# A change to a kernel

A Trainium2 kernel in raw Bass. Each change is traced through the code before it is run; then its result is given, and at the end why.

## The inputs

From the reference program:

~~~python
kernel_name = 'mk_gnn_resnorm_d4_gnn_r8_1d918b'
~~~

The reference program's inputs, by name, type and shape:

~~~text
x: float32 [12500, 64]
src: int32 [200000]
dst: int32 [200000]
edge_attr_32: float32 [200000, 32]
edge_type_16: int32 [200000]
L0_gnn_W1: float32 [64, 256]
L0_gnn_b1: float32 [256]
L0_gnn_W2: float32 [256, 64]
L0_gnn_b2: float32 [64]
L1_gnn_mW1: float32 [160, 128]
L1_gnn_mb1: float32 [128]
L1_gnn_mW2: float32 [128, 64]
L1_gnn_mb2: float32 [64]
L1_gnn_uW1: float32 [128, 128]
L1_gnn_ub1: float32 [128]
L1_gnn_uW2: float32 [128, 64]
L1_gnn_ub2: float32 [64]
L2_gnn_Wl1: float32 [64, 128]
L2_gnn_Wr1: float32 [64, 128]
L2_gnn_b1: float32 [128]
L2_gnn_gamma1: float32 [128]
L2_gnn_beta1: float32 [128]
L2_gnn_Wl2: float32 [128, 64]
L2_gnn_Wr2: float32 [128, 64]
L2_gnn_b2: float32 [64]
L3_gnn_weight: float32 [16, 64, 64]
~~~

## The kernel

This version passes the check below. Parts that the changes do not touch are left out, as marked.

~~~python
from contextlib import ExitStack
import concourse.bass as bass
from concourse import mybir
from concourse.alu_op_type import AluOpType as ALU
F32 = mybir.dt.float32
I32 = mybir.dt.int32
I16 = mybir.dt.int16
ACT = mybir.ActivationFunctionType
AX = mybir.AxisListType
N = 12500
E = 200000
D = 64
H = 128
DE = 32
R = 16
P = 128
GROUP = 8
SUPER = GROUP * P
SLOTS = 4
AHEAD = SLOTS * GROUP
SUPERS = -(-E // (SUPER * SLOTS)) * SLOTS
TURNS = SUPERS // SLOTS
CHUNKS = SUPERS * GROUP
FILLED = -(-E // P)
UNIT = 250
HALF = UNIT // 2
UNITS = N // UNIT
WIN = P - DE
NPAD = N + P + 44
LAYERS = 5
LN_EPS = 1e-5
# ... lines 32 to 55 stand in the diff
    with ctx:
        def sb(name, shape, dt=F32):
            return ctx.enter_context(nc.sbuf_tensor(name, shape, dt))
        def sem(name):
            return ctx.enter_context(nc.semaphore(name))
        def dram(name, shape, dt=F32):
            return nc.dram_tensor(name, shape, dt, kind="Internal").ap()
        near_tab = dram("near_tab", [NPAD, H])
        far_tab = dram("far_tab", [N, H])
        x2_tab = dram("x2_tab", [N, D])
        h_tab = dram("h_tab", [N, H])
        rel_tab = dram("rel_tab", [N * R, D])
        dst_rows = dram("dst_rows", [1, (SUPERS + 2) * SUPER], I16)
        X = sb("X", [P, 2 * UNITS, D + 1])
        AGG = sb("AGG", [P, NPAD])
        HT = sb("HT", [P, N])
# ... lines 72 to 74 left out
        DREL = sb("DREL", [P, SUPERS + 1, GROUP])
# ... lines 76 to 80 left out
        G = sb("G", [P, SLOTS, GROUP, P])
        OH = sb("OH", [P, 2, GROUP, WIN])
# ... lines 83 to 90 left out
        HID = HT[:, o:o + 2 * SUPER].rearrange("p (b e) -> p b e", b=2)
# ... lines 92 to 109 left out
        ONES = sb("ONES", [P, HALF])
        ZERO = sb("ZERO", [P, UNIT])
# ... lines 112 to 121 stand in the diff
        uw1b = sb("uw1b", [D, H])
        u1 = sb("u1", [D + 1, H])
        mu = sb("mu", [H, H])
        ub1c = sb("ub1c", [P, 1])
        uw2 = sb("uw2", [P, D])
        wl1 = sb("wl1", [D, H])
        wr1 = sb("wr1", [D, H])
        gam = sb("gam", [P, 1])
        bet = sb("bet", [P, 1])
        wl2 = sb("wl2", [P, D])
        wr2 = sb("wr2", [P, D])
        wrel = sb("wrel", [D, R * D])
# ... lines 134 to 139 stand in the diff
        HB = POS[:, 0:UNIT]
        Y = sb("Y", [P, 2, H])
# ... lines 142 to 149 left out
        STG = sb("STG", [P, 2, R * D])
# ... lines 151 to 156 left out
        BSC = sb("BSC", [P, 1])
        BSH = sb("BSH", [P, 1])
# ... lines 159 to 162 left out
        PH = [pb("PH0", [P, SUPER]), pb("PH1", [P, SUPER])]
        PAG = pb("PAG", [P, 512])
        CONST = pb("CONST", [P, 512])
        NA = pb("NA", [P, 512])
        NB = pb("NB", [P, 512])
# ... lines 168 to 170 left out
        CROW_P = CONST[:, P:P + H]
# ... lines 172 to 186 left out
        onehot_ready = sem("onehot_ready")
        summed = sem("summed")
        added = sem("added")
        act_go, dve_go = sem("act_go"), sem("dve_go")
# ... lines 191 to 197 left out
        mixed = sem("mixed")
        relu_done = sem("relu_done")
# ... lines 200 to 205 stand in the diff
        y_ready = [sem(f"y_ready{p}") for p in range(LAYERS)]
        var_ready = [sem(f"var_ready{p}") for p in range(LAYERS)]
        root_ready = [sem(f"root_ready{p}") for p in range(LAYERS)]
        x_new = [sem(f"x_new{p}") for p in range(LAYERS)]
        x_kept = [sem(f"x_kept{p}") for p in range(LAYERS)]
        flipped = [sem(f"flipped{p}") for p in range(LAYERS)]
        flip_copied = [sem(f"flip_copied{p}") for p in range(LAYERS)]
# ... lines 213 to 219 stand in the diff
        l2_flipped, l2_kept, l2_stats = sem("l2_flipped"), sem("l2_kept"), sem("l2_stats")
        bn_step, bn_var, bn_root, bn_ready = sem("bn_step"), sem("bn_var"), sem("bn_root"), sem("bn_ready")
        bn_rows = sem("bn_rows")
        bn_shifted, bn_relu = sem("bn_shifted"), sem("bn_relu")
        l3_hot, l3_products, l3_scaled = sem("l3_hot"), sem("l3_products"), sem("l3_scaled")
        l3_map, l3_map_copied = sem("l3_map"), sem("l3_map_copied")
# ... lines 226 to 232 stand in the diff
            (GROW[:, :], gamma.rearrange("h o -> o h").to_broadcast([P, H])),
            (ub1c[:, :], ub1), (uw2[:, :], uW2), (wl1[:, :], Wl1), (wr1[:, :], Wr1), (gam[:, :], gamma),
            (bet[:, :], beta), (wl2[:, :], Wl2), (wr2[:, :], Wr2), (wrel[:, :], Wrel),
# ... lines 236 to 238 left out
        def rows_of(tab, u):
            return tab[bass.ds(u * UNIT, UNIT), :].rearrange("(a p) c -> p a c", p=HALF)
# ... lines 241 to 249 left out
        def stage_of_turn(eng, turn_units, node, h):
            lo, hi = turn_units
            with eng.If(hi > lo):
                node(nc.s_assert_within(lo, 0, UNITS - 1), h)
                if h == SLOTS - 1:
                    second = eng.snap(lo + 1)
                    with eng.If(hi > second):
                        units(eng, second, hi, node)
        def units(eng, lo, hi, node):
            with eng.Fori(lo, hi) as u:
                for h in range(SLOTS):
# ... lines 261 to 267 stand in the diff
            return i * (16 * GROUP) + 16 * GROUP * (TURNS * p + 1)
        @block.sync
        def _(sp):
# ... lines 271 to 273 left out
            sp.dma_start(AGG[0:D, 0:N], xT).then_inc(loaded, 16)
# ... lines 275 to 278 left out
            sp.dma_start(near_tab[N:N + P, :], ZERO[:, 0:H]).then_inc(rows_out, 16)
            sp.dma_start(near_tab[N + P:NPAD, :], ZERO[0:NPAD - N - P, 0:H]).then_inc(rows_out, 16)
            sp.wait_ge(prep, ROWS_READY)
            sp.dma_start(dst_rows[0, 0:SUPERS * SUPER].rearrange("(p c) -> p c", p=P), DST16).then_inc(rows_out, 16)
            sp.dma_start(dst_rows[0, SUPERS * SUPER:].rearrange("(p c) -> p c", p=P),
                         ZERO[:, 0:GROUP].bitcast(I16)).then_inc(rows_out, 16)
# ... lines 285 to 319 left out
            with sp.If(regular < 1):
                stream(0, 0)
                stream(1, 1)
                with sp.Fori(0, TURNS) as i:
                    for h in range(SLOTS):
                        sp.wait_ge(pre_done, i * SLOTS + (h + 2))
                        sp.sem_inc(sp_go, 1)
                        stream(i * SLOTS + (h + 2), h % 2)
            sp.wait_ge(stored[4], all_stored(4))
        @block.gpsimd
        def _(pool):
# ... lines 331 to 337 left out
            def gathers(p, s):
                numbers = IDX3 if p == 4 else SRC
                h = s % SLOTS
                if p == 1:
# ... lines 342 to 348 stand in the diff
                        out=G[:, h, j, 0:tabs[p].shape[1]], out_offset=None, in_=tabs[p],
                        in_offset=bass.IndirectOffsetOnAxis(ap=numbers[:, c:c + 1], axis=0),
                    ).then_inc(gathered[h], 16 * (GROUP - j if j == filled - 1 else 1))
# ... lines 352 to 358 stand in the diff
                    pool.wait_ge(stored[2], all_stored(2))
                if p == 4:
                    pool.wait_ge(prep, TABLES_READY)
                    pool.wait_ge(stored[3], all_stored(3))
                for s in range(SUPERS):
                    gathers(p, s)
                    if p == 0 and s == 0:
                        pool.wait_ge(prep, SPANS_READY)
# ... lines 367 to 369 left out
        @block.scalar
# ... lines 371 to 386 stand in the diff
            def flip_copy(p, u):
                m = D + 1 if p == 1 else D
                act.wait_ge(flipped[p], u + 1)
                nc.scalar.activation(XT[0:m, :], PT[0:m, :], ACT.Copy).then_inc(flip_copied[p], 1)
            def tile_free(p, u):
                act.wait_ge(stored[p], u * STORE[p] + STORE[p])
# ... lines 393 to 399 stand in the diff
                        last = nc.scalar.activation(POS[:, a * UNIT:(a + 1) * UNIT], NA[:, a * UNIT:(a + 1) * UNIT],
                                                    ACT.Relu, bias=b1c[:, a:a + 1])
                    last.then_inc(l0_pos, 1)
                    act.wait_ge(l0_pos, u + 1)
                    nc.scalar.activation(NA[:, 0:2 * UNIT], NEG[:, :], ACT.Exp).then_inc(l0_exp, 1)
                if stage == 2:
                    root(0, u)
# ... lines 407 to 421 stand in the diff
                    act.wait_ge(l1_hidden, u + 1)
                    nc.scalar.activation(POS[:, 0:UNIT], NA[:, 0:UNIT], ACT.Relu, bias=ub1c[:, 0:1])\
                        .then_inc(l1_relu, 1)
                if stage == 3:
                    root(1, u)
                    act.wait_ge(x_new[1], u + 1)
# ... lines 428 to 434 stand in the diff
                    act.wait_ge(l2_products, u + 1)
                    for a in range(2):
                        last = nc.scalar.activation(Y2[0:HALF, a, :], NA[0:HALF, a * H:(a + 1) * H], ACT.Copy,
                                                    scale=IU[0:HALF, a:a + 1])
                    last.then_inc(l2_scaled, 1)
                    root(2, u)
                if stage == 3:
                    act.wait_ge(h_ready, u + 1)
                    act.dma_start(rows_of(h_tab, u), GH[0:HALF, :, :]).then_inc(stored[2], 16)
                    act.wait_ge(l2_flipped, u + 1)
                    act.sem_inc(act_go, 1)
# ... lines 446 to 454 stand in the diff
                        last = nc.scalar.activation(Y2[0:HALF, a, 0:D], NB[0:HALF, a * D:(a + 1) * D], ACT.Copy,
                                                    scale=IU[0:HALF, a:a + 1])
# ... lines 457 to 460 left out
                        root(3, u, 3, k)
# ... lines 462 to 479 stand in the diff
                    act.wait_ge(x_new[4], u + 1)
                    act.dma_start(rows_of(out, u), XS[0:HALF, :, :]).then_inc(stored[4], 16)
            def batch_norm_root():
                act.wait_ge(bn_var, 1)
                nc.scalar.activation(BT[:, 1:2], BT[:, 0:1], ACT.Sqrt).then_inc(bn_root, 1)
# ... lines 485 to 490 stand in the diff
            nc.scalar.copy(AGG[:, N:NPAD], ZERO[:, 0:NPAD - N]).then_inc(agg_zero, 1)
            act.wait_ge(loaded, ALL_LOADED)
            act.dma_start(X[0:HALF, :, 0:D], x.rearrange("(a p) c -> p a c", p=HALF)).then_inc(x_loaded, 16)
            act.wait_ge(prep, TABLES_READY)
            act.sem_inc(act_go, 1)
            act.wait_ge(x_loaded, 16)
            def straight():
                for p in range(LAYERS):
                    if p and p != 3:
                        act.wait_ge(x_kept[p - 1], UNITS)
                    if p == 3:
                        act.wait_ge(bn_ready, 1)
# ... lines 503 to 521 stand in the diff
                for p in range(LAYERS):
                    if p and p != 3:
                        act.wait_ge(x_kept[p - 1], UNITS)
                    if p == 2:
                        act.wait_ge(ef_in[1], 48 * (SUPERS // 2 + 1))
                    if p == 3:
                        act.wait_ge(bn_ready, 1)
                        act.wait_ge(stored[2], all_stored(2))
                    with act.Fori(0, TURNS) as i:
                        turn_units = units_of_turn(act, i)
                        for h in range(SLOTS):
                            if p == 1:
                                act.wait_ge(mixed, i * SLOTS + (SLOTS + h + 1))
                                nc.scalar.activation(HID[:, h % 2, :], HID[:, h % 2, :], ACT.Relu).then_inc(relu_done, 1)
                            if p == 3:
                                act.wait_ge(bn_shifted, i * SLOTS + (h + 1))
                                nc.scalar.activation(G[:, h, :, :], G[:, h, :, :], ACT.Relu).then_inc(bn_relu, 1)
                            if h == 0:
                                act.wait_ge(added, i * SLOTS + (SUPERS * p + 2))
                                act.sem_inc(act_go, 1)
# ... lines 542 to 553 left out
        def _(dve):
            step = [0]
            def link(ins):
                step[0] += 1
# ... lines 558 to 564 stand in the diff
            link(nc.vector.tensor_copy(DF, DI))
            DFv = DF.rearrange("p (s j) -> p s j", j=GROUP)
            link(nc.vector.tensor_reduce(MM[:, 0:SUPERS], DFv, AX.X, ALU.max))
            link(nc.vector.tensor_reduce(MR[:, 0:SUPERS], DFv, AX.X, ALU.min))
# ... lines 569 to 625 left out
            def one_hot(b, d):
                return nc.vector.tensor_tensor(OH[:, b, :, :], IOTA_P.unsqueeze(1).to_broadcast([P, GROUP, WIN]),
                                               d.unsqueeze(2).to_broadcast([P, GROUP, WIN]), ALU.is_equal)
# ... lines 629 to 648 left out
            def add_window(m, at):
                dst = AGG[0:m, bass.ds(at, WIN)]
# ... lines 651 to 707 left out
            def layer_norm(p, u, run, n=1, k=0):
# ... lines 709 to 722 left out
                if p < 4:
                    dve.wait_ge(x_new[p], u + 1)
                    move(X[0:HALF, bass.ds(u * 2, 2), 0:D], XS[0:HALF, :, :]).then_inc(x_kept[p], 1)
# ... lines 726 to 735 left out
            def node0(u, stage):
                if stage == 1:
                    run, done = steps_of(0, u)
                    dve.wait_ge(l0_hidden, u + 1)
                    for a_ in range(2):
                        last = nc.vector.tensor_scalar(NEG[:, a_ * UNIT:(a_ + 1) * UNIT],
                                                       NA[:, a_ * UNIT:(a_ + 1) * UNIT],
# ... lines 743 to 748 stand in the diff
                    move(INV[0:HALF, bass.ds(u * 2, 2)], SS[0:HALF, :])
                    dve.wait_ge(l0_pos, u + 1)
                    dve.wait_ge(l0_exp, u + 1)
                    nc.vector.scalar_tensor_tensor(NEG[:, :], NA[:, 0:2 * UNIT], -1.0, POS[:, :], ALU.add, ALU.add)\
                      .then_inc(l0_elu, 1)
                if stage == 2:
                    run, done = steps_of(0, u, 2)
                    dve.wait_ge(y_ready[0], u + 1)
                    run(nc.vector.tensor_tensor(Y[0:HALF, :, 0:D], halves(NB[0:HALF, 0:2 * D]), XU[0:HALF, :, 0:D],
                                                ALU.add))
                    layer_norm(0, u, run)
                    done()
            def node1(u, stage):
                if stage == 3:
                    run, done = steps_of(1, u)
                    dve.wait_ge(y_ready[1], u + 1)
                    run(nc.vector.tensor_tensor(Y[0:HALF, :, 0:D], halves(NB[0:HALF, 0:2 * D]), XU[0:HALF, :, 0:D],
                                                ALU.add))
                    layer_norm(1, u, run)
                    done()
            def node2(u, stage):
                if stage == 2:
                    run, done = steps_of(2, u)
                    dve.wait_ge(l2_scaled, u + 1)
                    run(nc.vector.tensor_tensor(Y[0:HALF, :, :], halves(NB[0:HALF, 0:2 * H], H), Y2[0:HALF, :, :],
                                                ALU.add))
                    inverse_norm(2, u, run, H, 1, 0)
                    for a_ in range(2):
                        last = nc.vector.tensor_scalar(Y2[0:HALF, a_, :], Y[0:HALF, a_, :], RS[0:HALF, a_:a_ + 1],
                                                       None, ALU.mult)
                    last.then_inc(l2_normed, 1)
                    dve.wait_ge(l2_normed, u + 1)
                    dve.wait_ge(stored[2], u * STORE[2] + STORE[2])
                    nc.vector.tensor_tensor(GH[0:HALF, :, :], Y2[0:HALF, :, :],
                                            GROW_P[0:HALF, :].unsqueeze(1).to_broadcast([HALF, 2, H]), ALU.mult)\
                      .then_inc(h_ready, 1)
                    done()
                if stage == 3:
                    dve.wait_ge(l2_kept, u + 1)
                    dve.sem_inc(dve_go, 1)
                    nc.vector.bn_stats(BST[:, bass.ds(u, 1), :].rearrange("p a c -> p (a c)"), NA[:, 0:UNIT])\
                      .then_inc(l2_stats, 1)
            def batch_norm():
                dve.wait_ge(l2_stats, UNITS + 1)
                nc.vector.bn_aggr(BMV[:, :], BST[:, :, :].rearrange("p u c -> p (u c)")).then_inc(bn_step, 1)
                dve.wait_ge(bn_step, 1)
                nc.vector.tensor_scalar(BT[:, 0:1], BMV[:, 1:2], BN_EPS, None, ALU.add).then_inc(bn_var, 1)
# ... lines 796 to 798 left out
                nc.vector.tensor_tensor(BSC[:, :], BT[:, 2:3], gam[:, :], ALU.mult).then_inc(bn_step, 1)
                dve.wait_ge(bn_step, 3)
                nc.vector.tensor_tensor(BT[:, 3:4], BMV[:, 0:1], BSC[:, :], ALU.mult).then_inc(bn_step, 1)
# ... lines 802 to 805 left out
                nc.vector.tensor_scalar(wl2[:, :], wl2[:, :], BT[:, 2:3], None, ALU.mult).then_inc(bn_step, 1)
                nc.vector.tensor_tensor(BSH[:, :], bet[:, :], BT[:, 3:4], ALU.subtract).then_inc(bn_ready, 1)
# ... lines 808 to 817 stand in the diff
                    inverse_norm(3, u, run, D, 3, k)
                    run(*[nc.vector.scalar_tensor_tensor(Y[0:HALF, a_, 0:D], Y[0:HALF, a_, 0:D], RS[0:HALF, a_:a_ + 1],
                                                         XU[0:HALF, a_, 0:D], ALU.mult, ALU.add) for a_ in range(2)])
                if stage == 1:
                    run, done = steps_of(3, u)
                    dve.wait_ge(l3_scaled, u + 1)
                    run(nc.vector.tensor_tensor(Y[0:HALF, :, 0:D], halves(NA[0:HALF, 0:2 * D]), Y2[0:HALF, :, 0:D],
                                                ALU.add))
                    add_normed(run, 0)
                    dve.sem_inc(dve_go, 1)
                if stage == 2:
                    run, done = steps_of(3, u, 5)
                    add_normed(run, 1)
                    layer_norm(3, u, run, 3, 2)
                    done()
            def node4(u, stage):
                if stage == 2:
                    run, done = steps_of(4, u)
                    dve.wait_ge(y_ready[4], u + 1)
                    run(nc.vector.tensor_tensor(Y[0:HALF, :, 0:D], halves(NB[0:HALF, 0:2 * D]), XU[0:HALF, :, 0:D],
                                                ALU.add))
                    layer_norm(4, u, run)
                    done()
            node = [node0, node1, node2, node3, node4]
            def straight():
                registers = [[dve.alloc_register(f"dve_first{b}_{k}") for k in range(SLOTS)] for b in range(2)]
                for p in range(LAYERS):
                    m = (D + 1, H, D, H, D)[p]
                    if p:
                        dve.wait_ge(cleared[p - 1], UNITS)
                    if p == 1:
                        hot_T(0, 0, 1, first=True)
# ... lines 850 to 855 stand in the diff
                        if p == 1 and s + 1 < SUPERS:
                            hot_T(s + 1, (s + 1) % 2, (s + 1) // 2 + 1)
                        if s:
                            add_straight(p, s - 1, starts[s - 1], m)
# ... lines 860 to 876 stand in the diff
                for p in range(LAYERS):
                    m = (D + 1, H, D, H, D)[p]
                    if p:
                        dve.wait_ge(cleared[p - 1], UNITS)
                        dve.sem_inc(dve_go, 1)
# ... lines 882 to 918 left out
        def _(pe):
            def mm(dst, lhsT, rhs, start=True, stop=True):
                return nc.tensor.matmul(dst, lhsT, rhs, start=start, stop=stop, skip_group_check=True)
            def with_bias(dst, lhsT, rhs, bias):
                mm(dst, lhsT, rhs, stop=False)
                return mm(dst, ONES[0:1, 0:HALF], bias, start=False)
            def half(a):
                return slice(a * HALF, (a + 1) * HALF)
            pe.sem_inc(more_done, 1)
            pe.sem_inc(pre_done, 1)
            pe.sem_inc(l2_stats, 1)
            pe.wait_ge(loaded, ALL_LOADED)
            mm(NA[:, 0:H], mw2T[:, :], uw1b[:, :])
            mm(NB[0:1, 0:H], mb2c[:, :], uw1b[:, :]).then_inc(products, 1)
            pe.wait_ge(prep, PREP_READY)
            pe.sem_inc(pe_go, 1)
            far = pe.alloc_register("pe_far")
# ... lines 936 to 945 stand in the diff
                pe.wait_ge(added, i * SLOTS + (SUPERS * p + h + 2))
                if p == 1:
                    pe.wait_ge(relu_done, i * SLOTS + (h + 1))
                elif p == 3:
                    pe.wait_ge(bn_relu, i * SLOTS + (h + 1))
                else:
                    pe.wait_ge(gathered[h], i * (16 * GROUP) + 16 * GROUP * (TURNS * p + 1))
                with pe.If(n > 1):
                    with pe.Fori(1, n) as it:
                        pe.reg_add(far, far, 1)
                        pe.wait_ge(far_hot, pe.snap(far))
                        sum_window(p, h, m).then_inc(far_summed, 1)
                    pe.reg_add(far, far, 1)
                    pe.wait_ge(far_hot, pe.snap(far))
                    pe.sem_inc(pe_go, 1)
                sum_window(p, h, m).then_inc(summed, 1)
            def pre(t, b, uses, first=False):
# ... lines 963 to 967 left out
                pe.sem_inc(pe_go, 1)
# ... lines 969 to 972 left out
                with pe.If(n > 1):
                    with pe.Fori(1, n) as it:
                        pe.reg_add(more, more, 1)
                        window = pe.snap(more)
                        landed = pe.snap(window * 16)
                        pe.wait_ge(more_in, landed)
                        pe.wait_ge(more_hot, window)
                        for j in range(GROUP):
                            c = slice(j * P, (j + 1) * P)
                            last = mm(PH[b][:, c], MIXT[0:WIN, b, c], MOREW, False, j % 4 == 3)
# ... lines 983 to 998 stand in the diff
                for j in range(GROUP):
                    c = slice(j * P, (j + 1) * P)
                    last = mm(PH[b][:, c], MIXT[:, b, c], MIXW[:, b, :], j % 4 == 0, j % 4 == 3)
                last.then_inc(pre_done, 1)
            def flip(p, tile, m):
# ... lines 1004 to 1056 stand in the diff
                    for a in range(2):
                        last = mm(NA[:, half(a)], Y2[0:HALF, a, :], IDENT[0:HALF, 0:HALF])
                    last.then_inc(l2_flipped, 1)
# ... lines 1060 to 1072 stand in the diff
                    flip(3, XS, D)
                    pe.wait_ge(flip_copied[3], u + 1)
                    for k in range(4):
                        c = slice(k % 2 * 512, k % 2 * 512 + 512)
                        mm(PH[k // 2][0:HALF, c], XT[0:D, half(k // 2)], wrel[:, c]).then_inc(l3_map, 1)
            def node4(u, stage):
                if stage == 1:
                    pe.wait_ge(staged[4], u + 1)
# ... lines 1081 to 1086 stand in the diff
                    m = (D + 1, H, D, H, D)[p]
                    if p == 1:
                        pre_straight(0)
# ... lines 1090 to 1100 stand in the diff
                for p in range(LAYERS):
                    m = (D + 1, H, D, H, D)[p]
# ... lines 1103 to 1158 left out
~~~

## The check

Each version is built for the chip and then run in the instruction-level simulator with its race detector on. The run must end, and the outputs must be finite and agree with the reference within bounds. A version can fail by a data race, a semaphore race, a deadlock, NaN or inf, wrong values, a read of memory that it has not written, or a refusal by the build. The simulator fills memory that was never written with NaN and refuses most reads of bytes that still belong to an earlier tile.

## Change 1, to the kernel above

~~~diff
--- before.py
+++ after.py
@@ -32,24 +32,29 @@
 BN_EPS = 1e-5
 NORM_FLOOR_SQ = 1e-24
 RMAX = bass.bass_isa.ReduceOp.max
-SPANS_READY, ROWS_READY, PREP_READY, TABLES_READY = 5, 43, 45, 48
+SPANS_READY, ROWS_READY, PREP_READY, TABLES_READY = 5, 44, 46, 49
 ROWS_OUT = 4 * 16
 CHAIN = [6, 4, 4, 12, 4]
-SEGMENTS = [(0, 25, 5), (25, 40, 3), (40, UNITS - 1, 1)]
+SEGMENTS = [(0, 25, 5), (25, 40, 3), (40, UNITS - 3, 1), (UNITS - 3, UNITS - 1, 0)]
+LAST = UNITS - 1
 def straight_schedule():
-    begins = [SLOTS * u + late for lo, hi, late in SEGMENTS for u in range(lo, hi)] + [SUPERS]
-    waiting = [(u, stage) for u in range(UNITS) for stage in range(4)]
+    begins = [SLOTS * u + late for lo, hi, late in SEGMENTS for u in range(lo, hi)]
+    waiting = [(u, stage) for u in range(LAST) for stage in range(4)]
     by_super = []
     for s in range(SUPERS):
         now = []
         while waiting and len(now) < 2:
             u, stage = waiting[0]
-            if begins[u] > s or (now and begins[u] + stage > s):
+            quick = stage > 0 and u >= SEGMENTS[-1][0]
+            if begins[u] > s or (now and begins[u] + stage - quick > s):
                 break
             now.append(waiting.pop(0))
         by_super.append(now)
-    return by_super, waiting
-SCHEDULE, LATE = straight_schedule()
+    assert not waiting and not by_super[-1]
+    return by_super
+SCHEDULE = straight_schedule()
+def filled_chunks(s):
+    return max(1, min(GROUP, FILLED - s * GROUP))
 def gnn_kernel(nc, x, xT, src_c, dst_c, dst_r, type_c, efT, W1, b1, W2, b2, mW1, mb1, mW2T, mb2,
                uW1, ub1, uW2, ub2, Wl1, Wr1, sb1, gamma, beta, Wl2, Wr2, sb2, Wrel, out):
     ctx = ExitStack()
@@ -112,10 +117,10 @@
         w1 = sb("w1", [D, 2 * H])
         b1c = sb("b1c", [P, 2])
         w2 = sb("w2", [P, 2, D])
-        rows = sb("rows", [1, 3 * D + 3 * H])
+        rows = sb("rows", [1, 3 * D + 2 * H])
         b2r, ub2r, sb2r = rows[:, 0:D], rows[:, D:2 * D], rows[:, 2 * D:3 * D]
-        mb1r = rows[:, 3 * D:3 * D + 2 * H]
-        sb1r = rows[:, 3 * D + 2 * H:3 * D + 3 * H]
+        mb1r = rows[:, 3 * D:3 * D + H]
+        sb1r = rows[:, 3 * D + H:3 * D + 2 * H]
         wfn = sb("wfn", [D, 2 * H])
         mw2T = sb("mw2T", [D, H])
         mb2c = sb("mb2c", [D, 1])
@@ -134,6 +139,7 @@
         Z = sb("Z", [P, UNIT])
         XU = sb("XU", [P, 2, D + 1])
         IU = sb("IU", [P, 2])
+        WARM = sb("WARM", [1, 1])
         XT = sb("XT", [D + 1, UNIT])
         POS = sb("POS", [P, 2 * UNIT])
         NEG = sb("NEG", [P, 2 * UNIT])
@@ -200,6 +206,7 @@
         more_in = sem("more_in")
         more_hot = sem("more_hot")
         more_done = sem("more_done")
+        kept = [sem(f"kept{p}") for p in range(LAYERS)]
         staged = [sem(f"staged{p}") for p in range(LAYERS)]
         cleared = [sem(f"cleared{p}") for p in range(LAYERS)]
         chain = [sem(f"chain{p}") for p in range(LAYERS)]
@@ -213,7 +220,9 @@
         stored = [sem(f"stored{p}") for p in range(LAYERS)]
         l0_hidden, l0_pos, l0_neg = sem("l0_hidden"), sem("l0_pos"), sem("l0_neg")
         l0_exp, l0_elu = sem("l0_exp"), sem("l0_elu")
-        l0_maps, l0_maps_copied = sem("l0_maps"), sem("l0_maps_copied")
+        l0_degree = sem("l0_degree")
+        l0_far, l0_near, l0_maps_copied = sem("l0_far"), sem("l0_near"), sem("l0_maps_copied")
+        far_stored = sem("far_stored")
         l1_hidden, l1_relu = sem("l1_hidden"), sem("l1_relu")
         l2_products, l2_scaled, l2_normed = sem("l2_products"), sem("l2_scaled"), sem("l2_normed")
         h_ready = sem("h_ready")
@@ -226,7 +235,7 @@
         early = [
             (IDX3[:, :], type_c),
             (w1[:, :], W1), (b1c[:, :], b1), (w2[:, :, :], W2.rearrange("(a p) c -> p a c", p=P)),
-            (b2r, b2), (ub2r, ub2), (sb2r, sb2), (mb1r[:, H:2 * H], mb1), (sb1r, sb1),
+            (b2r, b2), (ub2r, ub2), (sb2r, sb2), (mb1r, mb1), (sb1r, sb1),
             (wfn[:, 0:H], mW1[0:D, :]), (wfn[:, H:2 * H], mW1[D:2 * D, :]),
             (MIXW[WIN:P, 0, :], mW1[2 * D:2 * D + DE, :]), (MIXW[WIN:P, 1, :], mW1[2 * D:2 * D + DE, :]),
             (mw2T[:, :], mW2T), (mb2c[:, :], mb2), (u1[0:D, :], uW1[0:D, :]), (uw1b[:, :], uW1[D:2 * D, :]),
@@ -261,7 +270,7 @@
                     node(nc.s_assert_within(u, 0, UNITS - 1), h)
         def first_left(eng):
             return eng.value_load(DONE_I[0:1, TURNS:TURNS + 1], min_val=0, max_val=UNITS)
-        STORE = [32, 16, 16, 32, 16]
+        STORE = [16, 16, 16, 64, 16]
         def all_stored(p):
             return STORE[p] * (UNITS + 1)
         def slot_gathered(p, i):
@@ -342,7 +351,7 @@
                     pool.wait_ge(mixed, s + 1)
                 else:
                     pool.wait_ge(summed, SUPERS * p + s + 1)
-                filled = max(1, min(GROUP, FILLED - s * GROUP))
+                filled = filled_chunks(s)
                 for j in range(filled):
                     c = s * GROUP + j
                     pool.indirect_dma_start(
@@ -352,7 +361,7 @@
             pool.wait_ge(first_in, 16)
             for p in range(LAYERS):
                 if p == 1:
-                    pool.wait_ge(stored[0], all_stored(0))
+                    pool.wait_ge(far_stored, all_stored(0))
                 if p == 2:
                     pool.wait_ge(stored[1], all_stored(1))
                 if p == 3:
@@ -371,16 +380,25 @@
         def _(act):
             def copy(dst, src_):
                 return nc.scalar.activation(dst, src_, ACT.Copy)
-            def fetch(p, u, m):
-                copy(Z[0:m, :], AGG[0:m, bass.ds(u * UNIT, UNIT)])
+            def keep(p, u):
+                if p == 0:
+                    nc.scalar.activation(WARM[:, :], ZERO[0:1, 0:1], ACT.Exp)
                 if p in (2, 3):
                     copy(IU[0:HALF, :], INV[0:HALF, bass.ds(u * 2, 2)])
-                last = copy(XU[0:HALF, :, :] if p else XU[0:HALF, :, 0:D],
-                            X[0:HALF, bass.ds(u * 2, 2), :] if p else X[0:HALF, bass.ds(u * 2, 2), 0:D])
-                last.then_inc(staged[p], 1)
+                if p == 3:
+                    nc.scalar.activation(HB, HT[:, bass.ds(u * UNIT, UNIT)], ACT.Relu,
+                                         bias=BSH[:, 0:1], scale=BSC[:, 0:1]).then_inc(l3_hot, 1)
+                copy(XU[0:HALF, :, :] if p else XU[0:HALF, :, 0:D],
+                     X[0:HALF, bass.ds(u * 2, 2), :] if p else X[0:HALF, bass.ds(u * 2, 2), 0:D]).then_inc(kept[p], 1)
+            def take_sums(p, u):
+                m = (D + 1, H, D, H, D)[p]
+                copy(Z[0:m, :], AGG[0:m, bass.ds(u * UNIT, UNIT)]).then_inc(staged[p], 1)
                 act.wait_ge(staged[p], u + 1)
                 act.sem_inc(act_go, 1)
                 copy(AGG[:, bass.ds(u * UNIT, UNIT)], ZERO[:, :]).then_inc(cleared[p], 1)
+            def fetch(p, u):
+                keep(p, u)
+                take_sums(p, u)
             def root(p, u, n=1, k=0):
                 act.wait_ge(var_ready[p], u * n + (k + 1))
                 nc.scalar.activation(SQ[0:HALF, :], VE[0:HALF, :], ACT.Sqrt).then_inc(root_ready[p], 1)
@@ -393,7 +411,7 @@
                 act.sem_inc(act_go, 1)
             def node0(u, stage):
                 if stage == 0:
-                    fetch(0, u, D + 1)
+                    fetch(0, u)
                 if stage == 1:
                     act.wait_ge(l0_neg, u + 1)
                     for a in range(2):
@@ -407,15 +425,19 @@
                 if stage == 3:
                     flip_copy(0, u)
                     tile_free(0, u)
-                    act.wait_ge(l0_maps, u + 1)
-                    nc.scalar.activation(STG[0:HALF, :, 0:2 * H], NA[0:HALF, :].rearrange("p (a c) -> p a c", a=2),
-                                         ACT.Copy).then_inc(l0_maps_copied, 1)
-                    act.wait_ge(l0_maps_copied, u + 1)
-                    act.dma_start(rows_of(far_tab, u), STG[0:HALF, :, 0:H]).then_inc(stored[0], 16)
-                    act.dma_start(rows_of(near_tab, u), STG[0:HALF, :, H:2 * H]).then_inc(stored[0], 16)
+                    act.wait_ge(far_stored, u * STORE[0] + STORE[0])
+                    act.sem_inc(act_go, 1)
+                    maps = [(l0_far, NA, 0, far_tab, far_stored), (l0_near, NB, H, near_tab, stored[0])]
+                    for k, (ready, bank, c, tab, landed) in enumerate(maps):
+                        act.wait_ge(ready, u + 1)
+                        nc.scalar.activation(STG[0:HALF, :, c:c + H],
+                                             bank[0:HALF, 0:2 * H].rearrange("p (a c) -> p a c", a=2), ACT.Copy)\
+                            .then_inc(l0_maps_copied, 1)
+                        act.wait_ge(l0_maps_copied, u * 2 + (k + 1))
+                        act.dma_start(rows_of(tab, u), STG[0:HALF, :, c:c + H]).then_inc(landed, 16)
             def node1(u, stage):
                 if stage == 0:
-                    fetch(1, u, H)
+                    fetch(1, u)
                 if stage == 1:
                     flip_copy(1, u)
                 if stage == 2:
@@ -428,7 +450,7 @@
                     act.dma_start(rows_of(x2_tab, u), XS[0:HALF, :, :]).then_inc(stored[1], 16)
             def node2(u, stage):
                 if stage == 0:
-                    fetch(2, u, D)
+                    fetch(2, u)
                 if stage == 1:
                     flip_copy(2, u)
                 if stage == 2:
@@ -446,9 +468,7 @@
                     nc.scalar.activation(HT[:, bass.ds(u * UNIT, UNIT)], NA[:, 0:UNIT], ACT.Copy).then_inc(l2_kept, 1)
             def node3(u, stage):
                 if stage == 0:
-                    fetch(3, u, H)
-                    nc.scalar.activation(HB, HT[:, bass.ds(u * UNIT, UNIT)], ACT.Relu,
-                                         bias=BSH[:, 0:1], scale=BSC[:, 0:1]).then_inc(l3_hot, 1)
+                    fetch(3, u)
                 if stage == 1:
                     act.wait_ge(l3_products, u + 1)
                     for a in range(2):
@@ -462,18 +482,19 @@
                 if stage == 3:
                     flip_copy(3, u)
                     tile_free(3, u)
-                    for a in range(2):
-                        for k in (2 * a, 2 * a + 1):
-                            c = slice(k % 2 * 512, k % 2 * 512 + 512)
-                            act.wait_ge(l3_map, u * 4 + (k + 1))
-                            nc.scalar.activation(STG[0:HALF, a, c], PH[a][0:HALF, c], ACT.Copy)\
-                                .then_inc(l3_map_copied, 1)
-                        act.wait_ge(l3_map_copied, u * 4 + (2 * a + 2))
-                        act.dma_start(rel_tab[bass.ds(u * (UNIT * R) + a * (HALF * R), HALF * R), :]
-                                      .rearrange("(p r) d -> p (r d)", r=R), STG[0:HALF, a, :]).then_inc(stored[3], 16)
+                    relations = R // 2
+                    rows_ = rel_tab[bass.ds(u * (UNIT * R), UNIT * R), :]\
+                        .rearrange("(a p b r) d -> a b p (r d)", a=2, p=HALF, r=relations)
+                    for k in range(4):
+                        a, b = k // 2, k % 2
+                        c = slice(b * 512, b * 512 + 512)
+                        act.wait_ge(l3_map, u * 4 + (k + 1))
+                        nc.scalar.activation(STG[0:HALF, a, c], PH[a][0:HALF, c], ACT.Copy).then_inc(l3_map_copied, 1)
+                        act.wait_ge(l3_map_copied, u * 4 + (k + 1))
+                        act.dma_start(rows_[a, b], STG[0:HALF, a, c]).then_inc(stored[3], 16)
             def node4(u, stage):
                 if stage == 0:
-                    fetch(4, u, D)
+                    fetch(4, u)
                 if stage == 2:
                     root(4, u)
                 if stage == 3:
@@ -485,6 +506,7 @@
             node = [node0, node1, node2, node3, node4]
             for p in range(LAYERS):
                 act.sem_inc(stored[p], STORE[p])
+            act.sem_inc(far_stored, STORE[0])
             act.wait_ge(zero_ready, 1)
             nc.scalar.copy(AGG[D:P, 0:N].rearrange("p (u n) -> p u n", n=UNIT),
                            ZERO[D:P, :].unsqueeze(1).to_broadcast([P - D, UNITS, UNIT])).then_inc(agg_zero, 1)
@@ -503,19 +525,30 @@
                         act.wait_ge(stored[2], all_stored(2))
                     for s in range(SUPERS):
                         h = s % SLOTS
+                        chunks = filled_chunks(s)
+                        if s == SUPERS - 1:
+                            keep(p, LAST)
+                            if p in (1, 2):
+                                node[p](LAST, 1)
                         if p == 1:
                             act.wait_ge(mixed, s + (SLOTS + 1))
-                            nc.scalar.activation(HID[:, h % 2, :], HID[:, h % 2, :], ACT.Relu).then_inc(relu_done, 1)
+                            mix = HID[:, h % 2, 0:chunks * P]
+                            nc.scalar.activation(mix, mix, ACT.Relu).then_inc(relu_done, 1)
                         if p == 3:
                             act.wait_ge(bn_shifted, s + 1)
-                            nc.scalar.activation(G[:, h, :, :], G[:, h, :, :], ACT.Relu).then_inc(bn_relu, 1)
+                            rows_ = G[:, h, 0:chunks, :]
+                            nc.scalar.activation(rows_, rows_, ACT.Relu).then_inc(bn_relu, 1)
                         for u, stage in SCHEDULE[s]:
                             if stage == 0:
+                                keep(p, u)
                                 act.wait_ge(added, SUPERS * p + s + 2)
-                            node[p](u, stage)
+                                take_sums(p, u)
+                            else:
+                                node[p](u, stage)
                     act.wait_ge(added, SUPERS * (p + 1) + 2)
-                    for u, stage in LATE:
-                        node[p](u, stage)
+                    take_sums(p, LAST)
+                    for stage in (2, 3) if p in (1, 2) else (1, 2, 3):
+                        node[p](LAST, stage)
                     if p == 2:
                         batch_norm_root()
             def turns():
@@ -558,7 +591,6 @@
                 ins.then_inc(prep, 1)
                 dve.wait_ge(prep, step[0])
             nc.vector.memset(ONES[:, :], 1.0)
-            nc.vector.memset(rows[:, 3 * D:3 * D + H], 0.0)
             nc.vector.memset(G[:, :, :, D:D + 1], 1.0).then_inc(summed, SLOTS)
             nc.vector.memset(ZERO[:, :], 0.0).then_inc(zero_ready, 1)
             dve.wait_ge(x_in, 16)
@@ -743,6 +775,7 @@
                                                        b1c[:, a_:a_ + 1], 0.0, ALU.add, ALU.min)
                     last.then_inc(l0_neg, 1)
                     degree = NB[0:HALF, 508:510]
+                    dve.wait_ge(l0_degree, u + 1)
                     move(X[0:HALF, bass.ds(u * 2, 2), D], degree)
                     run(nc.vector.tensor_scalar(IU[0:HALF, :], degree, 1.0, None, ALU.max))
                     run(nc.vector.reciprocal(SS[0:HALF, :], IU[0:HALF, :]))
@@ -808,10 +841,10 @@
                 dve.wait_ge(bn_rows, 1)
                 move(CROW_P, NA[:, 0:H]).then_inc(bn_step, 1)
                 dve.wait_ge(bn_step, 9)
-            def shift(p, i, h):
-                rows_ = G[:, h, :, :]
+            def shift(p, i, h, chunks=GROUP):
+                rows_ = G[:, h, 0:chunks, :]
                 dve.wait_ge(gathered[h], slot_gathered(p, i))
-                nc.vector.tensor_tensor(rows_, rows_, CROW_P.unsqueeze(1).to_broadcast([P, GROUP, H]), ALU.add)\
+                nc.vector.tensor_tensor(rows_, rows_, CROW_P.unsqueeze(1).to_broadcast([P, chunks, H]), ALU.add)\
                   .then_inc(bn_shifted, 1)
             def node3(u, stage):
                 def add_normed(run, k):
@@ -850,6 +883,7 @@
                     starts = {}
                     for s in range(SUPERS):
                         h = s % SLOTS
+                        chunks = filled_chunks(s)
                         if h == 0:
                             for k, w0 in enumerate(starts_of(dve, registers[s // SLOTS % 2], s)):
                                 starts[s + k] = w0
@@ -860,17 +894,21 @@
                         if p == 1:
                             dve.wait_ge(pre_done, s + 2)
                             dve.wait_ge(gathered[h], slot_gathered(p, s // SLOTS))
-                            nc.vector.tensor_tensor(HID[:, h % 2, :], PH[h % 2][:, :],
-                                                    G[:, h, :, :].rearrange("p j c -> p (j c)"), ALU.add)\
+                            edges = chunks * P
+                            nc.vector.tensor_tensor(HID[:, h % 2, 0:edges], PH[h % 2][:, 0:edges],
+                                                    G[:, h, 0:chunks, :].rearrange("p j c -> p (j c)"), ALU.add)\
                               .then_inc(mixed, 1)
                         if p == 3:
-                            shift(p, s // SLOTS, h)
-                        one_hot((s + 1) % 2, DREL[:, s + 1, :]).then_inc(onehot_ready, 1)
+                            shift(p, s // SLOTS, h, chunks)
+                        if s + 1 < SUPERS:
+                            one_hot((s + 1) % 2, DREL[:, s + 1, :]).then_inc(onehot_ready, 1)
                         for u, stage in SCHEDULE[s]:
                             node[p](u, stage)
                     add_straight(p, SUPERS - 1, starts[SUPERS - 1], m)
-                    for u, stage in LATE:
-                        node[p](u, stage)
+                    for stage in range(4):
+                        node[p](LAST, stage)
+                    if p < LAYERS - 1:
+                        one_hot(0, DREL[:, 0, :]).then_inc(onehot_ready, 1)
                     if p == 2:
                         batch_norm()
             def turns():
@@ -936,10 +974,10 @@
             more = pe.alloc_register("pe_more")
             for reg in (far, more):
                 pe.reg_mov(reg, 0)
-            def sum_window(p, h, m):
+            def sum_window(p, h, m, chunks=GROUP):
                 msg = HID[:, h % 2, :].rearrange("p (j c) -> p j c", j=GROUP) if p == 1 else G[:, h, :, :]
-                for j in range(GROUP):
-                    last = mm(PAG[0:m, 0:WIN], msg[:, j, 0:m], OH[:, h % 2, j, :], j == 0, j == GROUP - 1)
+                for j in range(chunks):
+                    last = mm(PAG[0:m, 0:WIN], msg[:, j, 0:m], OH[:, h % 2, j, :], j == 0, j == chunks - 1)
                 return last
             def sum_super(p, i, h, n, m):
                 pe.wait_ge(onehot_ready, i * SLOTS + (SUPERS * p + h + 1))
@@ -983,16 +1021,16 @@
                         last.then_inc(more_done, 1)
             def sum_straight(p, s, m):
                 h = s % SLOTS
+                if s == 0:
+                    pe.wait_ge(onehot_ready, SUPERS * p + 1)
                 if p == 1:
                     pe.wait_ge(relu_done, s + 1)
                 elif p == 3:
                     pe.wait_ge(bn_relu, s + 1)
                 else:
-                    if p == 0 and s == 0:
-                        pe.wait_ge(onehot_ready, 1)
                     pe.wait_ge(added, SUPERS * p + s + 2)
                     pe.wait_ge(gathered[h], slot_gathered(p, s // SLOTS))
-                sum_window(p, h, m).then_inc(summed, 1)
+                sum_window(p, h, m, filled_chunks(s)).then_inc(summed, 1)
             def pre_straight(t):
                 b = t % 2
                 pe.wait_ge(hotT_ready, t + 1)
@@ -1004,53 +1042,67 @@
                 for a in range(2):
                     last = mm(PT[0:m, half(a)], tile[0:HALF, a, 0:m], IDENT[0:HALF, 0:HALF])
                 last.then_inc(flipped[p], 1)
-            def node0(u, stage):
-                if stage == 1:
+            def node0(u, stage, parts=(0, 1)):
+                if stage == 1 and 0 in parts:
+                    for a in range(2):
+                        mm(NB[0:HALF, a * D:(a + 1) * D], ONES[0:1, 0:HALF], b2r, a == 0, False)
+                if stage == 1 and 1 in parts:
                     pe.wait_ge(staged[0], u + 1)
                     for a in range(2):
-                        mm(NA[:, a * UNIT:(a + 1) * UNIT], w1[:, a * H:(a + 1) * H], Z[0:D, :])
-                        last = mm(NB[0:HALF, 508 + a:509 + a], Z[D:D + 1, half(a)], ONES[D:D + 1, 0:1])
+                        last = mm(NA[:, a * UNIT:(a + 1) * UNIT], w1[:, a * H:(a + 1) * H], Z[0:D, :])
                     last.then_inc(l0_hidden, 1)
+                    for a in range(2):
+                        last = mm(NB[0:HALF, 508 + a:509 + a], Z[D:D + 1, half(a)], ONES[D:D + 1, 0:1], False)
+                    last.then_inc(l0_degree, 1)
                 if stage == 2:
                     pe.wait_ge(l0_elu, u + 1)
                     for a in range(2):
                         dst = NB[0:HALF, a * D:(a + 1) * D]
-                        mm(dst, NEG[:, half(a)], w2[:, 0, :], stop=False)
-                        mm(dst, NEG[:, UNIT + a * HALF:UNIT + (a + 1) * HALF], w2[:, 1, :], False, False)
-                        last = mm(dst, ONES[0:1, 0:HALF], b2r, False)
+                        mm(dst, NEG[:, half(a)], w2[:, 0, :], False, False)
+                        last = mm(dst, NEG[:, UNIT + a * HALF:UNIT + (a + 1) * HALF], w2[:, 1, :], False)
                     last.then_inc(y_ready[0], 1)
                 if stage == 3:
                     pe.wait_ge(x_new[0], u + 1)
                     flip(0, XS, D)
                     pe.wait_ge(flip_copied[0], u + 1)
                     for a in range(2):
-                        last = with_bias(NA[0:HALF, a * 2 * H:(a + 1) * 2 * H], XT[0:D, half(a)], wfn[:, :], mb1r)
-                    last.then_inc(l0_maps, 1)
-                    pe.wait_ge(l0_maps_copied, u + 1)
+                        last = mm(NA[0:HALF, a * H:(a + 1) * H], XT[0:D, half(a)], wfn[:, 0:H])
+                    last.then_inc(l0_far, 1)
+                    for a in range(2):
+                        last = with_bias(NB[0:HALF, a * H:(a + 1) * H], XT[0:D, half(a)], wfn[:, H:2 * H], mb1r)
+                    last.then_inc(l0_near, 1)
+                    pe.wait_ge(l0_maps_copied, u * 2 + 2)
                     pe.sem_inc(pe_go, 1)
-            def node1(u, stage):
+            def node1(u, stage, parts=(0, 1)):
                 if stage == 1:
-                    pe.wait_ge(staged[1], u + 1)
+                    pe.wait_ge(kept[1], u + 1)
                     flip(1, XU, D + 1)
-                if stage == 2:
+                if stage == 2 and 0 in parts:
                     pe.wait_ge(flip_copied[1], u + 1)
                     mm(NA[:, 0:UNIT], u1[:, :], XT[:, :], stop=False)
+                    for a in range(2):
+                        mm(NB[0:HALF, a * D:(a + 1) * D], ONES[0:1, 0:HALF], ub2r, a == 0, False)
+                if stage == 2 and 1 in parts:
+                    pe.wait_ge(staged[1], u + 1)
                     mm(NA[:, 0:UNIT], mu[:, :], Z[:, :], False).then_inc(l1_hidden, 1)
                 if stage == 3:
                     pe.wait_ge(l1_relu, u + 1)
                     for a in range(2):
-                        last = with_bias(NB[0:HALF, a * D:(a + 1) * D], POS[:, half(a)], uw2[:, :], ub2r)
+                        last = mm(NB[0:HALF, a * D:(a + 1) * D], POS[:, half(a)], uw2[:, :], False)
                     last.then_inc(y_ready[1], 1)
-            def node2(u, stage):
+            def node2(u, stage, parts=(0, 1)):
                 if stage == 1:
-                    pe.wait_ge(staged[2], u + 1)
+                    pe.wait_ge(kept[2], u + 1)
                     flip(2, XU, D)
-                if stage == 2:
+                if stage == 2 and 0 in parts:
                     pe.wait_ge(flip_copied[2], u + 1)
                     pe.wait_ge(l2_stats, u + 1)
                     for a in range(2):
-                        mm(NA[0:HALF, a * H:(a + 1) * H], Z[0:D, half(a)], wl1[:, :])
-                        last = with_bias(NB[0:HALF, a * H:(a + 1) * H], XT[0:D, half(a)], wr1[:, :], sb1r)
+                        with_bias(NB[0:HALF, a * H:(a + 1) * H], XT[0:D, half(a)], wr1[:, :], sb1r)
+                if stage == 2 and 1 in parts:
+                    pe.wait_ge(staged[2], u + 1)
+                    for a in range(2):
+                        last = mm(NA[0:HALF, a * H:(a + 1) * H], Z[0:D, half(a)], wl1[:, :])
                     last.then_inc(l2_products, 1)
                 if stage == 3:
                     pe.wait_ge(l2_normed, u + 1)
@@ -1060,13 +1112,15 @@
             def batch_norm_row():
                 pe.wait_ge(bn_ready, 1)
                 mm(NA[:, 0:H], BC[:, 2:3].to_broadcast([P, P]), IDENT[:, :]).then_inc(bn_rows, 1)
-            def node3(u, stage):
-                if stage == 1:
+            def node3(u, stage, parts=(0, 1)):
+                if stage == 1 and 0 in parts:
+                    pe.wait_ge(l3_hot, u + 1)
+                    for a in range(2):
+                        with_bias(NA[0:HALF, a * D:(a + 1) * D], HB[:, half(a)], wr2[:, :], sb2r)
+                if stage == 1 and 1 in parts:
                     pe.wait_ge(staged[3], u + 1)
-                    pe.wait_ge(l3_hot, u + 1)
-                    for a in range(2):
-                        mm(NB[0:HALF, a * D:(a + 1) * D], Z[:, half(a)], wl2[:, :])
-                        last = with_bias(NA[0:HALF, a * D:(a + 1) * D], HB[:, half(a)], wr2[:, :], sb2r)
+                    for a in range(2):
+                        last = mm(NB[0:HALF, a * D:(a + 1) * D], Z[:, half(a)], wl2[:, :])
                     last.then_inc(l3_products, 1)
                 if stage == 3:
                     pe.wait_ge(x_new[3], u + 1)
@@ -1081,6 +1135,22 @@
                     for a in range(2):
                         last = mm(NB[0:HALF, a * D:(a + 1) * D], Z[0:D, half(a)], IDENT[0:D, 0:D])
                     last.then_inc(y_ready[4], 1)
+            def last_unit_early(p):
+                if p in (0, 3):
+                    node[p](LAST, 1, (0,))
+                if p in (1, 2):
+                    node[p](LAST, 1)
+                    node[p](LAST, 2, (0,))
+            def last_unit(p):
+                if p in (0, 3):
+                    node[p](LAST, 1, (1,))
+                    node[p](LAST, 2)
+                if p in (1, 2):
+                    node[p](LAST, 2, (1,))
+                if p == 4:
+                    node4(LAST, 1)
+                else:
+                    node[p](LAST, 3)
             node = [node0, node1, node2, node3, node4]
             def straight():
                 for p in range(LAYERS):
@@ -1090,11 +1160,12 @@
                     for s in range(SUPERS):
                         if p == 1 and s + 1 < SUPERS:
                             pre_straight(s + 1)
-                        sum_straight(p, s, m)
                         for u, stage in SCHEDULE[s]:
                             node[p](u, stage)
-                    for u, stage in LATE:
-                        node[p](u, stage)
+                        if s == SUPERS - 1:
+                            last_unit_early(p)
+                        sum_straight(p, s, m)
+                    last_unit(p)
                     if p == 2:
                         batch_norm_row()
             def turns():
~~~

### Trace

1. Hunks in order.
   - Constants: prep thresholds go from 43/45/48 to 44/46/49. SEGMENTS gains a fourth range, LAST = 49, LATE is gone, `quick` relaxes stage spacing, and `filled_chunks` is new.
   - `rows` shrinks by H. WARM [1,1] is added. Semaphores `kept`, `l0_degree`, `l0_far`, `l0_near` and `far_stored` are added; `l0_maps` is removed.
   - STORE becomes [16,16,16,64,16]. Pool waits on `far_stored` for p == 1.
   - ACT: `fetch` splits into `keep` and `take_sums`; node0 and node3 stage 3 are re-split; the loop changes.
   - DVE: one memset is removed, a wait on `l0_degree` is added, chunk-limited operations appear, and the one_hot placement changes.
   - PE: chunk-limited `sum_window`, a bias pre-load in NB, `parts`, unit stages placed before `sum_straight`, and `last_unit`.

2. Constants. E = 200000 and SUPER = 1024, so SUPERS = ceil(200000/4096)*4 = 49*4 = 196. FILLED = ceil(1562.5) = 1563. For s = 195, s*8 = 1560 and chunks = 3. For s = 194, 1552 leaves 11, so 8. Only the last super is short.

3. Prep count. The hunk removes `nc.vector.memset(rows[...])`, which has no `link`, so prep loses nothing there. The constants still rise by one from ROWS_READY on, while SPANS_READY stays 5. No added `link(` appears in the printed diff; added lines in DVE are the `l0_degree` wait, chunk changes, one_hot moves and the loop over LAST that replaces the LATE loop. Could `step` reach 49? `link` does `ins.then_inc(prep, 1)` then `dve.wait_ge(prep, step[0])`. The hunk ending at `dve.wait_ge(x_in, 16)` and the next at the degree line bound lines 569 to 625, which the diff does not alter. Prep's total is therefore unchanged, unless other engines or later prep lines increment it, and these are also unaltered.

4. Consequence of step 3. Every hunk of the diff is shown, and none adds an increment of prep. In the passing version TABLES_READY was 48. If the total was 48, `act.wait_ge(prep, TABLES_READY)` with 49 never passes. Could the total exceed 48? The thresholds are running counts reached at milestones (rows, then prep, then tables). A milestone one later would pass only if another prep increment follows the 48th. Lines 569 to 625 are left out, so the total is not printed. The three constants all shift by the same one, which is the pattern of one step inserted between SPANS_READY and ROWS_READY; no such step is in the diff.

5. Could an increment have been added through something indirect, such as a loop over a changed constant? Prep work depends on SUPERS, SLOTS, TURNS and UNITS, none altered. SEGMENTS changed from three entries to four: `SEGMENTS = [(0, 25, 5), (25, 40, 3), (40, UNITS - 3, 1), (UNITS - 3, UNITS - 1, 0)]`. The prep code may well loop over SEGMENTS to compute the regularity flag or `DONE_I` comparison, one linked operation per segment. SEGMENTS is a module constant, and its other printed user is only `begins`. A `late` table checked against the real spans on the device is needed for `regular`, since the straight schedule is valid only if units complete by those supers. Four segments against three give exactly one more linked step, after SPANS_READY and before ROWS_READY. That accounts for 43→44, 45→46 and 48→49 and corrects the reading of step 4; the loop itself is in left-out lines.

6. Schedule. Units 0..24 begin at 4u+5, 25..39 at 4u+3, 40..46 at 4u+1, 47 at 188, 48 at 192. begins has 49 entries and waiting covers 49 units. For u = 48: stage 0 at s = 192; stage 1 has quick = 1, so begins + 1 - 1 = 192 fits as second. Stage 2 comes first at 193 (the first entry needs only begins ≤ s), and stage 3 needs 192+3-1 = 194 > 193, so it goes alone at 194. `by_super[195]` is empty and the assert holds. For u = 46, begin 185: stages at 185, 186, 187, 188; at 188 stage 3 is taken first, then unit 47 stage 0 with 188 ≤ 188. Stage 1 follows at 189, with stage 2 (188+2-1 = 189) too, and stage 3 at 190. The transition of segments, u = 24 at 101 and u = 25 at 103: 24 runs 101,102,103,104, where at 103 stage 2 is first and stage 3 needs 104. At 104 stage 3 and 25 stage 0 go; 105 takes stage 1 and stage 2 (103+2). Fine.

7. Order across engines per super. PE at super s now issues the node stages before `sum_straight(s)`. ACT stage 0 at s waits `added >= 196p+s+2`. With one initial `added` increment implied by PE's wait of the same value for super s, that means super s-1's window is added. DVE does `add_straight(p, s-1)` in iteration s before its nodes, and `summed` of s-1 was issued by PE in iteration s-1. Thus ACT's stage 0 at s depends only on s-1; PE stage 1 placed before sum s depends on `staged` (in layers 1 and 2 on `kept`). No loop.

8. Layer 1 PE stage at s, say stage 2 then sum s: it needs `flip_copied`, from ACT node1 stage 1 in the same super or an earlier one. ACT at s first waits `mixed >= s+5`, from DVE before its nodes, which needs `pre_done >= s+2`, i.e. pre t = s with one seed. PE issues `pre_straight(s+1)` first in iteration s; its PH buffer needs t-2's mix, s-1, already ahead in DVE. Closes. For p = 3, ACT waits `bn_shifted` from `shift`, DVE before its nodes. DVE `one_hot((s+1)%2)` overwrites the buffer of sum s-1, already waited for by `add_straight(s-1)`.

9. `onehot_ready` counts. Formerly 196 increments per layer including the one at s = 195; now 195 plus one after the last unit for p < 4. The wait `SUPERS * p + 1` at s = 0 in layer p is met by the initial one plus 196p. For p in (1,3), PE for s>0 relies on relu_done/bn_relu: DVE issues `mixed` s before one_hot(s+1), but one_hot(s) came in iteration s-1, before mixed s on DVE. DVE starts in order; and the relu chain waits on a later DVE completion. Sum s in p = 0 waits `added >= s+2`, a later DVE instruction as well. That form is the old code's too; the new s == 0 wait adds cover.

10. one_hot(0) at layer end overwrites OH[0], read by sum 194; add_straight(194) waited for it. Good.

11. LAST. ACT at s = 195: `keep(p, 49)` and, for p = 1, 2, `flip_copy`. PE's `last_unit_early` runs before sum 195 and flips after `kept >= 50`. ACT keep(49) needs no wait on XU's previous readers: XU of unit 48 is read by DVE at stage 1, 2 or 3, by layer (in p = 2 not at all), and in p = 1 and 2 by PE's flip at stage 1. In p = 1, stage 3 of unit 48 is at super 194, where ACT itself waits `x_new[1] >= 49`, so DVE has finished with XU. The same holds in the other layers, through `flip_copy` in p = 0, 2 and 3 and through the wait on `x_new[4]` in p = 4. `keep(p, u)` before the `added` wait for a normal unit follows the prior unit's stage 3 likewise. For p = 3, HB aliases POS and is read by PE stage 1 of the previous unit, closed by l3_products. In keep p = 0, WARM is written repeatedly by ACT with nobody reading it; ACT to ACT WAW, each pair separated by ACT's own wait on `staged[0]`, which a later ACT copy raises.

12. ACT deadlock at s = 195, p = 1: node1(49,1) waits `flipped >= 50`, PE issues that at 195, before sum 195. PE `node1(49,2,(0,))` waits flip_copied, ACT gives it before its `mixed` wait. Good. For p = 2, PE waits `l2_stats >= 50`, from DVE node2(48,3) at 194 plus the seed. Good.

13. NB accumulation, p = 0. The bias matmul a = 0 has start True, clearing the bank's bits on partitions 0–127 (125 rows round up); a = 1 overwrites since bits are clear; degree columns 508, 509 use start False, bits clear, overwrite; then w2 adds on. Per the Trainium skill, a clear covers the whole bank by quadrant, so this single start is the right form. For p = 0 the previous NB contents (near maps) were copied before `l0_maps_copied`. For node0(49, 1, (0,)) PE has waited `l0_maps_copied >= 98`. DVE reads degree after `l0_degree`; PE's w2 writes to NB wait `l0_elu`, after it. Meanwhile PE bank writes against DVE's NA read order by l0_hidden, a different bank.

14. p = 1: NB bias at stage 2 of unit u+1, after DVE's read of NB for unit u. PE waited `flip_copied[1] >= u+1`, and ACT reaches that copy after x_new[1] of u. Good. The same start rule holds. p = 2: NB with_bias uses start True per half; a = 0's group completes before a = 1 starts, no harm. NA: Z wl1 likewise. p = 3 with early NA: both halves complete. NA's last reader was DVE `halves(NA)` for unit 48, before x_new.

15. Stage 3 node0: NA far maps written after flip_copied; ACT reads NA under `l0_far` while PE writes NB. `tile_free(0,u)` waits stored[0] 16u+16; far_stored likewise covers the far half of STG. Pool for p = 1 waits `far_stored` only; sp's near_tab reader still uses stored[0] in left-out lines, with all_stored(0) = 16*51. STORE[3] = 64 matches four DMAs.

16. Short super. HID and G beyond 3 chunks are not read, since `sum_window` uses three. PH is still filled whole. WARM reads ZERO after zero_ready. `rows_` pattern "(a p b r) d" with 2*125*2*8 = 4000 = UNIT*R closes, and column b*512 = 8*64 agrees.

17. Forecast. A count not visible is prep: the shift by one is explained by a fourth segment only if unseen code loops over SEGMENTS. The riskiest new access is the bias pre-load into NB across unit boundaries, closed by `pe.wait_ge(l0_maps_copied, u * 2 + 2)`. No printed line yields a failure, so a pass is forecast, with deadlock on prep as the remaining risk.

Verdict before the run: it passes the check (chance of passing: 77 in 100).

### Result

The version failed with a data race.

~~~text
PsumBankConflict: PSUM bank conflict (core 0): PE WRITE(NB) and the earlier PE WRITE(NB) both use PSUM bank 7, partitions 0-31, and nothing orders them: the earlier instruction is PE instruction #52 and engine PE is only synchronized with PE instructions through #42. PSUM collision: two Tensor Engine matmuls from different row tiles (stationary operands at SBUF partitions 0 and 64, tiling mode 32x128) write the same PSUM bank quadrant (partitions 0-124 and 0-124) without ordering. The PE array runs different row tiles of one tiling mode concurrently; on trn2 this is NRT error 1004 (PSUM_COLLISION) at 4 or more fp32 columns per matmul and silently wrong sums at 1-2 columns.
Prior Instruction I-55655 :  PE Matmult out=[dt.float32@NB_set+64:[[512, 125], [1, 64]]] in=[dt.float32@rows_set:[[448, 1], [1, 64]], dt.float32@ONES_set:[[125, 1], [1, 125]]] start_tensor_calc=False stop_tensor_calc=False tile_size=(32, 128) tile_position=(0, 0) 
Current Instruction I-55659 :  PE Matmult out=[dt.float32@NB_set+508:[[512, 125], [1, 1]]] in=[dt.float32@ONES_set+8000:[[125, 1], [1, 1]], dt.float32@Z_set+16000:[[250, 1], [1, 125]]] start_tensor_calc=False stop_tensor_calc=True tile_size=(32, 128) tile_position=(64, 0) 
~~~

## Trying a fix

The message pairs two PE matmuls into bank 7. The earlier, #52, is the second bias preload of node0: `ONES[0:1, 0:HALF]`, `b2r`, output NB+64, row tile 0. The current one is the first degree matmul: output NB+508, inputs at Z+16000 and ONES+8000, both partition 64, row tile 64. Both run in mode 32x128. PE knows only #42 complete; the wait on `staged[0]` does not prove #52 complete here, nor do the `w1` matmuls to NA. The change moved the bias from after `l0_elu` to in front of the degree, which set this off. PE must wait for a completion that follows #52. `l0_hidden` comes from the later second `w1` matmul and serves both the normal and last-unit paths. Every other printed matmul starts at partition 0.

~~~diff
--- before.py
+++ after.py
@@ -1052,4 +1052,5 @@
                         last = mm(NA[:, a * UNIT:(a + 1) * UNIT], w1[:, a * H:(a + 1) * H], Z[0:D, :])
                     last.then_inc(l0_hidden, 1)
+                    pe.wait_ge(l0_hidden, u + 1)
                     for a in range(2):
                         last = mm(NB[0:HALF, 508 + a:509 + a], Z[D:D + 1, half(a)], ONES[D:D + 1, 0:1], False)
~~~

Matmuls complete in program order, so `l0_hidden` at u + 1 proves both bias writes done before row tile 64 writes NB. Only PE raises that semaphore, once per unit, and its next increment follows this wait, so no cycle or miscount arises. The degree columns still find clear bits, and `l0_elu` still orders `w2` after them. The remaining risk is a fault hidden behind this early stop, such as a later layer's reordered access. Chance of passing: 84 in 100.

The patched version passed the check.

The run confirms that PE now counts the bias preloads complete before the degree matmuls; the patched version was not run on a chip. The patch cures the fault. It also waits for both `w1` matmuls, which write NA and which the rule does not require to be finished. "PE must wait for a completion that follows #52" is too strict: an increment on that bias matmul itself would also serve. No other printed place needs mending.

## Why change 1 failed

The Trainium skill's PSUM page decides: different row tiles may not access one bank at the same time, and software must order them. Before the change the bias came after `pe.wait_ge(l0_elu, u + 1)`, a chain through `l0_hidden`, then carried by the last degree matmul.

The rule is a real chip hazard. Two 250-column `w1` matmuls lie between the pair, so whether these two would overlap is unclear.

The trace in hindsight. Step 13 went wrong. It treated NB only as a matter of `has_written` bits ("this single start is the right form") and checked order against ACT and DVE, never PE against PE across row tiles. The printed operands `ONES[0:1, 0:HALF]` and `Z[D:D + 1, half(a)]`, with D = 64, already showed the two row positions.

Step 7's "one initial `added` increment" is also off. The final wait `SUPERS * (p + 1) + 2` after 196 adds per layer implies two. Its conclusion about super s-1 stands. Step 14's count is one short: for the bias of unit u+1 the PE wait on `flip_copied[1]` is for u+2, and its conclusion stands.

Step 5 says that the only other printed user of SEGMENTS is `begins`. That is false: `quick = stage > 0 and u >= SEGMENTS[-1][0]` uses it too, as step 6 takes into account.

The prep deadlock raised in steps 3 to 5 is not a fault: the patched version keeps those thresholds and passes. That unseen code loops over SEGMENTS stays an inference, as those lines are left out.

Step 17's "No printed line yields a failure" is false for the reason given under step 13.

To carry over. When a matmul is added or moved, or a wait is dropped, compare the start partitions of its stationary operand with those of the other matmuls that write the same PSUM bank and quadrant. Between differing row tiles of one tiling mode, find a wait that rests on the completion of the earlier matmul, directly or through a chain over other engines, or an explicit drain of PE between the two.
